# A change to a kernel

A Trainium2 kernel in raw Bass. Each change is traced through the code before it is run; then its result is given, and at the end why.

## The inputs

From the reference program:

~~~python
kernel_name = 'mk_early_fusion_embed_d1_tok_img768_r4_34a771'
~~~

The reference program's inputs, by name, type and shape:

~~~text
x: float32 [8, 3, 518, 518]
x_txt: int32 [8, 32]
L0_tok_conv_w: float32 [192, 3, 16, 16]
L0_tok_conv_b: float32 [192]
L0_tok_pos_table: float32 [1024, 192]
L0_txt_weight: float32 [192, 50257]
L0_attn_W_attn: float32 [192, 576]
L0_attn_b_attn: float32 [576]
L0_attn_P_q: float32 [192, 96]
L0_attn_P_k: float32 [192, 96]
L0_attn_P_v: float32 [192, 96]
L0_attn_W_back: float32 [96, 192]
L0_attn_W_proj: float32 [192, 192]
L0_attn_b_proj: float32 [192]
L0_ffn_w1: float32 [768, 192]
L0_ffn_g1: float32 [192]
L0_ffn_w2: float32 [192, 768]
L0_ffn_g2: float32 [768]
~~~

## The kernel

This version passes the check below. Parts that the changes do not touch are left out, as marked.

~~~python
from contextlib import ExitStack
import concourse.bass as bass
from concourse import mybir
F32 = mybir.dt.float32
BF16 = mybir.dt.bfloat16
I32 = mybir.dt.int32
ALU = mybir.AluOpType
ACT = mybir.ActivationFunctionType
AX_X = mybir.AxisListType.X
P = 128
B, C_IN, IMG, PATCH = 8, 3, 518, 16
SIDE = IMG // PATCH
NPATCH = SIDE * SIDE
NTXT = 32
S = NPATCH + NTXT
D, DC, H = 192, 96, 12
HD = DC // H
DH = D // 2
DFF = 768
KC = C_IN * PATCH * PATCH
KT = KC // P
NT = NPATCH // P
NTT = NT + 1
GRP = 4
W = GRP * P
HALVES = NT // GRP
NGRP = B * HALVES
TXT_TILES = B * NTXT // P
NPART = 6
KROWS = NPART * HD
MROW = 64
KALL = MROW + 3
VW = HD + 1
TOK = B * S
CT = TOK // P
FT = DFF // P
UPW = DFF // 2
NEG = -1.0e30
MAGIC = 1.5 * 2.0 ** 23
LN_EPS, RMS_EPS, Q_EPS = 1e-5, 1e-6, 1e-5
PARTS_Q = (0, 1, 2, 0, 1, 0)
PARTS_K = (0, 0, 0, 1, 1, 2)
def s2_chunks(j):
    left = S - P * j
    n = -(-left // 512)
    w = -(-left // (n * 32)) * 32
    return [(c * w, min(w, left - c * w)) for c in range(n)]
CHUNKS = [(j, a, w) for j in range(NTT) for a, w in s2_chunks(j)]
NS2 = len(CHUNKS)
DONE_AT = [max(n for n, c in enumerate(CHUNKS) if c[0] == j) + 1 for j in range(NTT)]
POFF = [sum(S - P * i for i in range(j)) for j in range(NTT)]
PCOLS = POFF[NT] + NTXT
S1_USES = [(i, 0, P * (i + 1)) for i in range(NT)] + [(NT, 0, NPATCH), (NT, NPATCH, NTXT)]
NS1 = len(S1_USES) + 2
RING2, RING3 = 2, 3
CONSTANTS = 7
NSETUP = 14
SUM_STEPS = 9 + NT + 2
WEIGHT_STEPS = SUM_STEPS + 16
FIRST, SECOND = 11, 9
NORM = 6
def early_fusion_kernel(nc, xT, idx, conv_w, conv_b, pos, emb, w_attn, p_q, p_k, p_v, w_back, w_proj, b_proj,
                        w1, g1, w2, g2, out):
    q_dram = nc.dram_tensor("q_stacked", (B, DC, NPART, S), BF16, kind="Internal").ap()
    k_dram = nc.dram_tensor("k_stacked", (B, DC, NPART, S), BF16, kind="Internal").ap()
    v_dram = nc.dram_tensor("v_tiles", (B, H, P, NTT, VW), F32, kind="Internal").ap()
    h_dram = nc.dram_tensor("embedded", (B, S, D), F32, kind="Internal").ap()
    h2_dram = nc.dram_tensor("attended", (TOK, D), F32, kind="Internal").ap()
    with ExitStack() as ctx:
        def sb(name, shape, dt=F32):
            return ctx.enter_context(nc.sbuf_tensor(name, shape, dt))
        def sem(name):
            return ctx.enter_context(nc.semaphore(name))
        psum = ctx.enter_context(nc.psum_tensor("psum", [P, 8, 512], F32))
        identf = sb("identf", [P, P])
        ident = sb("ident", [P, P], BF16)
        tri = sb("tri", [P, P], BF16)
        ones = sb("ones", [P, P])
# ... lines 79 to 84 left out
        wat = sb("wat", [DH, 6, D + 1])
        pqkv = sb("pqkv", [DH, 6, DC])
        wqkv = sb("wqkv", [DH + 1, 2, 3, DC])
        wbt = sb("wbt", [DH, 2, DC])
        wpj = sb("wpj", [DH, 2, D])
        wout = sb("wout", [DC + 1, D])
        w1f = sb("w1f", [DH, 2, DFF])
        w2f = sb("w2f", [P, FT, D])
        w1q = sb("w1q", [DH, 2, DFF], BF16)
# ... lines 94 to 107 left out
        zT = sb("zT", [DH + 1, 2, W])
        split = sb("split", [DC, 2, 3, W], BF16)
        rest = sb("rest", [DC, 2, W])
        vA = sb("vA", [P, H, GRP, VW])
        qs = sb("qs", [P, RING2, S], BF16)
        ks = sb("ks", [P, RING2, S], BF16)
        vs = sb("vs", [P, RING2, NTT, VW])
        pT = sb("pT", [P, RING2, PCOLS])
        nmax = sb("nmax", [P, NTT + 1])
        nmrest = sb("nmrest", [P, NTT])
        nmparts = sb("nmparts", [P, NTT, 3], BF16)
        rden = sb("rden", [P, NTT])
        cx = sb("cx", [P, NTT, DC])
        cxT = sb("cxT", [DC + 1, RING3, P])
        hB = sb("hB", [P, NTT, D])
        h2B = sb("h2B", [P, RING3, D])
        hC = sb("hC", [P, RING3, D])
# ... lines 125 to 139 left out
        setup_loaded = sem("setup_loaded")
        const_step = sem("const_step")
        weights_step = sem("weights_step")
# ... lines 143 to 154 left out
        qkv_loaded = [sem("qkv_loaded0"), sem("qkv_loaded1")]
        hB_loaded = sem("hB_loaded")
        s1_done, s1_read = sem("s1_done"), sem("s1_read")
        parts_step, parts_ready = sem("parts_step"), sem("parts_ready")
        s2_done, exp_done = sem("s2_done"), sem("exp_done")
        av_done, rden_ready, av_read = sem("av_done"), sem("rden_ready"), sem("av_read")
        cxT_done, cxT_copied = sem("cxT_done"), sem("cxT_copied")
        proj_done, h2_ready = sem("proj_done"), sem("h2_ready")
        h2_stored = [sem(f"h2_stored{i}") for i in range(RING3)]
        hC_loaded = [sem(f"hC_loaded{i}") for i in range(RING3)]
# ... lines 165 to 173 left out
        def own_wait(eng):
            eng.sem_inc(waits_met, 1)
# ... lines 176 to 185 left out
        def stage_b(eng, before, head_step, after):
            with eng.Fori(0, B) as b:
                before(b)
                with eng.Fori(0, H // 2 - 1) as pair:
                    for par in range(RING2):
                        head_step(b, pair, par, True)
                head_step(b, H // 2 - 1, 0, True)
                head_step(b, H // 2 - 1, 1, False)
                after(b)
# ... lines 195 to 197 left out
        vP = psum[:, 6, 0:GRP * DC].rearrange("p (t c) -> p t c", t=GRP)
        s1P = [psum[:, 2 * i:2 * i + 2, :].rearrange("p a b -> p (a b)") for i in range(RING2)]
        s2P = [psum[:, 4 + i, :] for i in range(RING3)]
        avP = psum[:, 7, 0:NTT * VW].rearrange("p (t c) -> p t c", t=NTT)
        cxTP = [psum[0:DC, 4 + i, 0:P] for i in range(RING3)]
        projP = [psum[:, i, 0:D] for i in range(RING3)]
        x1TP = psum[0:DH, 0, 0:P].bitcast(BF16).rearrange("p (a t) -> p a t", a=2)
        upP = psum[:, 1:3, 0:UPW]
        x2TP = psum[:, 3, 0:FT * P // 2].bitcast(BF16).rearrange("p (f t) -> p f t", f=FT)
        downP = psum[:, 4, 0:D]
        foldP = [psum[0:DH + 1, a, 0:3 * DC].rearrange("p (m c) -> p m c", m=3) for a in range(2)]
        woutP = psum[0:DC, 2, 0:D]
        wsumP = psum[:, 3, 0:2]
        @block.sync
        def _(sp):
            sp.dma_start(idx_sb[:], idx).then_inc(idx_loaded, 16)
            sp.dma_start(wat[:], w_attn).then_inc(setup_loaded, 16)
            sp.dma_start(pqkv[:, 0:2, :], p_q).then_inc(setup_loaded, 16)
            sp.dma_start(pqkv[:, 2:4, :], p_k).then_inc(setup_loaded, 16)
# ... lines 217 to 219 left out
            sp.dma_start(posb[:], pos).then_inc(setup_loaded, 16)
            sp.dma_start(convb[:], conv_b.partition_broadcast(P)).then_inc(setup_loaded, 16)
            sp.dma_start(g1b[:], g1.partition_broadcast(P)).then_inc(setup_loaded, 16)
            sp.dma_start(g2b[:], g2.partition_broadcast(P)).then_inc(setup_loaded, 16)
            sp.dma_start(wbt[:], w_back).then_inc(setup_loaded, 16)
            sp.dma_start(wpj[:], w_proj).then_inc(setup_loaded, 16)
            sp.dma_start(wout[DC:DC + 1, :], b_proj).then_inc(setup_loaded, 16)
            sp.dma_start(w1f[:], w1).then_inc(setup_loaded, 16)
            sp.dma_start(w2f[:], w2).then_inc(setup_loaded, 16)
            sp.dma_start(xt[:, 1], xT[1]).then_inc(x_loaded[1], 16)
            def store_group(g, b, half, tiles):
# ... lines 231 to 279 left out
            with sp.Fori(0, B) as b:
                sp.wait_ge(h2_ready, b * NTT + RING3)
                sp.dma_start(hB[:, 0:NT, :], h_dram[bass.ds(b, 1), 0:NPATCH, :].rearrange("a (t p) d -> (a p) t d", p=P)
                             ).then_inc(hB_loaded, 16)
                sp.dma_start(hB[0:NTXT, NT, :], h_dram[bass.ds(b, 1), NPATCH:S, :].rearrange("a t d -> (a t) d")
                             ).then_inc(hB_loaded, 16)
                with sp.Fori(0, H // 2) as pair:
                    for par in range(2):
                        head = pair * 2 + par
                        sp.wait_ge(av_done, b * H + head + 1)
                        sp.dma_start(qs[0:KROWS, par, :],
                                     q_dram[bass.ds(b, 1), bass.ds(head * HD, HD)].rearrange("a r s t -> (a r s) t")
                                     ).then_inc(qkv_loaded[par], 16)
                        sp.dma_start(ks[0:KROWS, par, :],
                                     k_dram[bass.ds(b, 1), bass.ds(head * HD, HD)].rearrange("a r s t -> (a r s) t")
                                     ).then_inc(qkv_loaded[par], 16)
                        sp.dma_start(vs[:, par, 0:NT, :],
                                     v_dram[bass.ds(b, 1), bass.ds(head, 1), :, 0:NT, :]
                                     .rearrange("a h p t c -> (a h p) t c")).then_inc(qkv_loaded[par], 16)
                        sp.dma_start(vs[0:NTXT, par, NT, :],
                                     v_dram[bass.ds(b, 1), bass.ds(head, 1), 0:NTXT, NT, :]
                                     .rearrange("a h p c -> (a h p) c")).then_inc(qkv_loaded[par], 16)
                for t in range(NTT):
                    rows = P if t < NT else NTXT
                    sp.wait_ge(h2_ready, b * NTT + t + 1 + RING3)
                    sp.dma_start(h2_dram[bass.ds(b * S + t * P, rows), :],
                                 h2B[0:rows, t % RING3, :]).then_inc(h2_stored[t % RING3], 16)
            for k in range(RING3):
                sp.wait_ge(h2_stored[k], 16 * (1 + B * NTT // RING3))
            def load_tile(row, k):
                sp.dma_start(hC[:, k, :], h2_dram[row, :]).then_inc(hC_loaded[k], 16)
# ... lines 311 to 325 left out
        def _(pool):
            for s, n in ((h_ready, RING2), (h_stored[0], 16), (h_stored[1], 16), (zT_done, 1), (zT_copied, 2), (v_done, 1),
                         (rest_ready, 2), (v_copied, 1), (qk_stored, 16 * 2 * NPART), (v_stored, 16),
                         (av_done, RING2), (s1_read, RING2), (exp_done, RING3), (av_read, 1), (cxT_done, 1),
                         (cxT_copied, RING3), (proj_done, RING3), (h2_ready, RING3), *((q, 16) for q in h2_stored),
                         *((q, 16) for q in out_stored), (x1T_done, 1), (x1T_copied, 1), (gelu_done, 1), (x2T_done, 1),
                         (x2T_copied, 1), (second_step, SECOND)):
                pool.sem_inc(s, n)
# ... lines 334 to 362 left out
                def link(m, ins):
                    ins.then_inc(norm_step, 1)
                    pool.wait_ge(norm_step, t * NORM + m)
# ... lines 366 to 387 left out
        def _(act):
            def group_a(g, tiles):
                cols = tiles * P
                act.wait_ge(zT_done, g + 2)
                act.wait_ge(v_done, g + 1)
                for a in range(2):
                    nc.scalar.copy(zT[0:DH, a, 0:cols], zTP[a][:, 0:cols]).then_inc(zT_copied, 1)
                act.wait_ge(qk_stored, g * (16 * 2 * NPART) + 16 * 2 * NPART)
                for which in range(2):
                    act.wait_ge(qk_done, g * 2 + which + 1)
                    nc.scalar.copy(split[:, which, 0, 0:cols], qkP[which][:, 0:cols]).then_inc(hi_ready, 1)
                act.wait_ge(v_done, g + 2)
                act.wait_ge(v_stored, g * 16 + 16)
                for t in range(tiles):
                    last = nc.scalar.copy(vA[:, :, t, 0:HD], vP[:, t, :].rearrange("p (h c) -> p h c", h=H))
                last.then_inc(v_copied, 1)
            act.wait_ge(weights_step, WEIGHT_STEPS)
            with act.Fori(0, NGRP) as g:
                group_a(g, GRP)
            group_a(NGRP, TXT_TILES)
            def exps(b, pair, par, following):
                seq = b * H + pair * 2 + par
                act.wait_ge(av_done, seq + 1)
                for n, (j, a, w) in enumerate(CHUNKS):
                    rows = P if j < NT else NTXT
                    act.wait_ge(s2_done, seq * NS2 + n + 1)
                    nc.scalar.activation(pT[0:rows, par, POFF[j] + a:POFF[j] + a + w], s2P[n % RING3][0:rows, 0:w],
                                         ACT.Exp).then_inc(exp_done, 1)
            def context_out(b):
                for t in range(NTT):
                    n = b * NTT + t
                    rows = P if t < NT else NTXT
                    act.wait_ge(cxT_done, n + 2)
                    act.wait_ge(proj_done, n + 1)
                    nc.scalar.copy(cxT[0:DC, t % RING3, 0:rows], cxTP[t % RING3][:, 0:rows]).then_inc(cxT_copied, 1)
            stage_b(act, lambda b: None, exps, context_out)
            def up_first(t, k, lap):
                act.wait_ge(x1T_done, t + 2)
                nc.scalar.copy(x1T[:], x1TP).then_inc(x1T_copied, 1)
                act.wait_ge(up_done, t + 1)
                act.wait_ge(first_step, t * FIRST + FIRST)
                nc.scalar.activation(gl[:, k, :].rearrange("p (a f) -> p a f", a=2), upP, ACT.Gelu,
                                     scale=stC[:, k, 13:14]).then_inc(gelu_done, 1)
            def down_second(t, k, lap):
                act.wait_ge(x2T_done, t + 2)
                nc.scalar.copy(x2T[:], x2TP).then_inc(x2T_copied, 1)
            stage_c(act, up_first, down_second)
        @block.vector
        def _(dve):
            count = [0]
            def link(ins):
                count[0] += 1
                ins.then_inc(weights_step, 1)
                dve.wait_ge(weights_step, count[0])
            for ap, value in ((ones[:], 1.0), (zT[DH:DH + 1, 1, :], 1.0), (vA[:, :, :, HD], 1.0), (cxT[DC:DC + 1], 1.0),
                              (qs[32:MROW], 0.0), (qs[MROW:96], 0.0), (ks[32:MROW], 0.0), (ks[MROW:96], 1.0),
                              (nmax[:], 0.0)):
                link(nc.vector.memset(ap, value))
            dve.wait_ge(setup_loaded, 16 * NSETUP)
            for t in range(NT):
                link(nc.vector.tensor_tensor(posb[:, t, :], posb[:, t, :], convb[:], ALU.add))
# ... lines 449 to 455 left out
                factor = HD ** -0.5 if m == 0 else 1.0
                for a in range(2):
                    link(nc.vector.tensor_scalar(wqkv[0:DH + a, a, m, :], foldP[a][0:DH + a, m, :], factor, None, ALU.mult))
            link(nc.vector.tensor_copy(wout[0:DC, :], woutP))
            link(nc.vector.tensor_scalar(wscale[:], wsumP, 1.0 / (D * DFF), Q_EPS, ALU.mult, ALU.max))
            link(nc.vector.reciprocal(winv[:], wscale[:]))
            link(nc.vector.tensor_scalar(wdq[:], wscale[:], 1.0 / 127.0, None, ALU.mult))
# ... lines 463 to 510 left out
            def maxima(seq):
                for u, (i, k0, w) in enumerate(S1_USES):
                    rows = P if i < NT else NTXT
                    col = i + (k0 > 0)
                    dve.wait_ge(s1_done, seq * NS1 + u + 1)
                    nc.vector.tensor_reduce(nmax[0:rows, col:col + 1], s1P[u % RING2][0:rows, 0:w], AX_X, ALU.max,
                                            negate=True).then_inc(s1_read, 1)
                dve.wait_ge(s1_read, seq * NS1 + len(S1_USES) + RING2)
                nc.vector.tensor_tensor(nmax[0:NTXT, NT:NTT], nmax[0:NTXT, NT:NTT], nmax[0:NTXT, NTT:NTT + 1], ALU.min
                                        ).then_inc(parts_step, 1)
                dve.wait_ge(parts_step, seq * 4 + 1)
                nc.vector.tensor_copy(nmparts[:, :, 0], nmax[:, 0:NTT]).then_inc(parts_step, 1)
                dve.wait_ge(parts_step, seq * 4 + 2)
                nc.vector.tensor_tensor(nmrest[:], nmax[:, 0:NTT], nmparts[:, :, 0], ALU.subtract).then_inc(parts_step, 1)
                dve.wait_ge(parts_step, seq * 4 + 3)
                nc.vector.tensor_copy(nmparts[:, :, 1], nmrest[:]).then_inc(parts_step, 1)
                dve.wait_ge(parts_step, seq * 4 + 4)
                nc.vector.tensor_tensor(nmparts[:, :, 2], nmrest[:], nmparts[:, :, 1], ALU.subtract
                                        ).then_inc(parts_ready, 1)
            def maxima_in(seq, par):
                dve.wait_ge(s1_done, seq * NS1 + NS1 - 1)
                nc.vector.tensor_copy(qs[MROW:KALL, par, 0:NPATCH], s1P[0][MROW:KALL, :]).then_inc(s1_read, 1)
                dve.wait_ge(s1_done, seq * NS1 + NS1)
                nc.vector.tensor_copy(qs[MROW:KALL, par, NPATCH:S], s1P[1][MROW:KALL, 0:NTXT]).then_inc(s1_read, 1)
            def head_step(b, pair, par, following):
                seq = b * H + pair * 2 + par
                if following:
                    maxima(seq + 1)
                av = avP
                dve.wait_ge(av_done, seq + 1 + RING2)
                nc.vector.reciprocal(rden[:, 0:NT], av[:, 0:NT, HD]).then_inc(rden_ready, 1)
                nc.vector.reciprocal(rden[0:NTXT, NT:NTT], av[0:NTXT, NT:NTT, HD]).then_inc(rden_ready, 1)
                dve.wait_ge(cxT_done, b * NTT + 1)
                dve.wait_ge(rden_ready, seq * 2 + 2)
                col = bass.ds((pair * 2 + par) * HD, HD)
                nc.vector.tensor_tensor(cx[:, 0:NT, col], av[:, 0:NT, 0:HD],
                                        rden[:, 0:NT].unsqueeze(2).to_broadcast([P, NT, HD]), ALU.mult)
                nc.vector.tensor_tensor(cx[0:NTXT, NT, col], av[0:NTXT, NT, 0:HD],
                                        rden[0:NTXT, NT:NTT].to_broadcast([NTXT, HD]), ALU.mult).then_inc(av_read, 1)
                if following:
                    maxima_in(seq + 1, 1 - par)
            def first_maxima(b):
                maxima(b * H)
                maxima_in(b * H, 0)
            def residual(b):
                dve.wait_ge(hB_loaded, b * 32 + 32)
                for t in range(NTT):
                    n = b * NTT + t
                    rows = P if t < NT else NTXT
                    dve.wait_ge(proj_done, n + 1 + RING3)
                    dve.wait_ge(h2_stored[t % RING3], (b * (NTT // RING3) + t // RING3) * 16 + 16)
                    nc.vector.tensor_tensor(h2B[0:rows, t % RING3, :], projP[t % RING3][0:rows], hB[0:rows, t, :], ALU.add
                                            ).then_inc(h2_ready, 1)
            stage_b(dve, first_maxima, head_step, residual)
            def quant_first(t, k, lap):
                s, h = stC[:, k, :], hC[:, k, :]
                base = t * FIRST
                def link(m, ins):
                    ins.then_inc(first_step, 1)
                    dve.wait_ge(first_step, base + m)
# ... lines 571 to 590 left out
                def link(m, ins):
                    ins.then_inc(second_step, 1)
                    dve.wait_ge(second_step, base + m)
# ... lines 594 to 613 left out
        def _(pe):
# ... lines 615 to 628 left out
            def group_a(g, half, lap, tiles):
                n0 = g * GRP
                if half is not None:
                    pe.wait_ge(x_loaded[half], lap * 16 + 16)
                    for t in range(tiles):
                        pe.wait_ge(h_ready, n0 + t + 1)
                        for k in range(KT):
                            last = mm(convP[t % RING2], xt[:, half, k, t * P:t * P + P], convw[:, k, :],
                                      start=k == 0, stop=k == KT - 1)
                        last.then_inc(conv_done, 1)
                pe.wait_ge(zT_copied, g * 2 + 2)
                for t in range(tiles):
                    pe.wait_ge(z_ready, n0 + t + 1)
                    for a in range(2):
                        last = nc.tensor.transpose(zTP[a][:, t * P:t * P + P], zA[:, t, a * DH:a * DH + DH], identf[:])
                last.then_inc(zT_done, 1)
                cols = tiles * P
                pe.wait_ge(zT_copied, g * 2 + 4)
                for which in range(2):
                    pe.wait_ge(rest_ready, g * 2 + which + 1)
                    for a in range(2):
                        last = mm(qkP[which][:, 0:cols], wqkv[0:DH + a, a, which, :], zT[0:DH + a, a, 0:cols],
                                  start=a == 0, stop=a == 1)
                    last.then_inc(qk_done, 1)
                pe.wait_ge(v_copied, g + 1)
                for t in range(tiles):
                    for a in range(2):
                        last = mm(vP[:, t, :], zT[0:DH + a, a, t * P:t * P + P], wqkv[0:DH + a, a, 2, :],
                                  start=a == 0, stop=a == 1)
                last.then_inc(v_done, 1)
# ... lines 659 to 662 left out
            def row_scores(seq, par, u):
                i, k0, w = S1_USES[u]
                rows = P if i < NT else NTXT
                place = s1P[u % RING2]
                pe.wait_ge(s1_read, seq * NS1 + u + 1)
                if rows < P:
                    own_wait(pe)
                diag = P * i - k0 if i < NT or k0 else None
                for c in range(0, w, 512):
                    cw = min(512, w - c)
                    last = mm(place[0:rows, c:c + cw], qs[0:KROWS, par, P * i:P * i + rows],
                              ks[0:KROWS, par, k0 + c:k0 + c + cw], start=True, stop=True, skip_group_check=True)
                    if diag is not None and c <= diag < c + cw:
                        last = mm(place[0:rows, diag:diag + rows], tri[0:rows, 0:rows], ident[0:rows, 0:rows],
                                  start=False, stop=True, skip_group_check=True)
                last.then_inc(s1_done, 1)
            def maxima_as_rows(seq):
                pe.wait_ge(parts_ready, seq + 1)
                pe.wait_ge(s1_read, seq * NS1 + NS1 - 1)
                for t in range(NT):
                    last = mm(s1P[0][MROW:KALL, P * t:P * t + P], nmparts[:, t, :], ident[:], start=True, stop=True)
                last.then_inc(s1_done, 1)
                pe.wait_ge(s1_read, seq * NS1 + NS1)
                own_wait(pe)
                mm(s1P[1][MROW:KALL, 0:NTXT], nmparts[0:NTXT, NT, :], ident[0:NTXT, 0:NTXT], start=True, stop=True
                   ).then_inc(s1_done, 1)
            def row_pass(seq, par):
                for u in range(len(S1_USES)):
                    row_scores(seq, par, u)
                maxima_as_rows(seq)
            def first_maxima(b):
                pe.wait_ge(qkv_loaded[0], b * (64 * (H // 2)) + 64)
                row_pass(b * H, 0)
            def head_step(b, pair, par, following):
                seq = b * H + pair * 2 + par
                def times_v(j):
                    pe.wait_ge(exp_done, seq * NS2 + DONE_AT[j] + RING3)
                    keys = P if j < NT else NTXT
                    if keys < P:
                        own_wait(pe)
                    for i in range(j, NTT):
                        rows = P if i < NT else NTXT
                        col = POFF[j] + P * (i - j)
                        last = mm(avP[0:rows, i, :], pT[0:keys, par, col:col + rows], vs[0:keys, par, j, :],
                                  start=(j == 0 and i == 0), stop=(i == j), skip_group_check=True)
                    if j == NT:
                        last.then_inc(av_done, 1)
                pe.wait_ge(s1_read, seq * NS1 + NS1 + RING2)
                if following:
                    lap = b * (H // 2) + pair + par
                    pe.wait_ge(qkv_loaded[1 - par], lap * 64 + 64)
                pe.wait_ge(av_read, seq + 1)
                n = 0
                for j in range(NTT):
                    keys = P if j < NT else NTXT
                    for a, w in s2_chunks(j):
                        place = s2P[n % RING3]
                        pe.wait_ge(exp_done, seq * NS2 + n + 1)
                        if keys < P:
                            own_wait(pe)
                        last = mm(place[0:keys, 0:w], ks[0:KALL, par, P * j:P * j + keys],
                                  qs[0:KALL, par, P * j + a:P * j + a + w], start=True, stop=True, skip_group_check=True)
                        if a == 0:
                            last = mm(place[0:keys, 0:keys], ident[0:keys, 0:keys], tri[0:keys, 0:keys],
                                      start=False, stop=True, skip_group_check=True)
                        last.then_inc(s2_done, 1)
                        n += 1
                    if following:
                        row_scores(seq + 1, 1 - par, j)
                        if j == NT:
                            row_scores(seq + 1, 1 - par, j + 1)
                    if j:
                        times_v(j - 1)
                times_v(NT)
                if following:
                    maxima_as_rows(seq + 1)
            def project(b):
                pe.wait_ge(av_read, b * H + H + 1)
                for t in range(NTT):
                    n = b * NTT + t
                    rows = P if t < NT else NTXT
                    pe.wait_ge(cxT_copied, n + 1)
                    if rows < P:
                        own_wait(pe)
                    nc.tensor.transpose(cxTP[t % RING3][:, 0:rows], cx[0:rows, t, :], identf[0:rows, 0:rows]
                                        ).then_inc(cxT_done, 1)
                    pe.wait_ge(h2_ready, n + 1)
                    pe.wait_ge(cxT_copied, n + 1 + RING3)
                    mm(projP[t % RING3][0:rows], cxT[:, t % RING3, 0:rows], wout[:], start=True, stop=True
                       ).then_inc(proj_done, 1)
                pe.wait_ge(h2_ready, b * NTT + NTT + RING3)
            stage_b(pe, first_maxima, head_step, project)
            def up_first(t, k, lap):
# ... lines 756 to 778 left out
def kernel(**inputs):
# ... lines 780 to 783 left out
    def tiles(x, rows):
        return np.ascontiguousarray(x.reshape(x.shape[0] // rows, rows, -1).transpose(1, 0, 2))
    side = SIDE * PATCH
    patches = a["x"][:, :, :side, :side].reshape(B, C_IN, SIDE, PATCH, SIDE, PATCH)
    patches = patches.transpose(1, 3, 5, 0, 2, 4).reshape(KT, P, NGRP, W)
    pos_ids = patch_positions()
    arrays = {
        "xT": np.ascontiguousarray(patches.transpose(2, 1, 0, 3)),
        "idx": np.ascontiguousarray(a["x_txt"].reshape(TXT_TILES, P).T),
        "conv_w": tiles(a["L0_tok_conv_w"].reshape(D, KC).T, P),
# ... lines 794 to 797 left out
        "p_q": tiles(a["L0_attn_P_q"], DH),
        "p_k": tiles(a["L0_attn_P_k"], DH),
        "p_v": tiles(a["L0_attn_P_v"], DH),
        "w_back": tiles(a["L0_attn_W_back"].T, DH),
        "w_proj": tiles(a["L0_attn_W_proj"], DH),
        "b_proj": a["L0_attn_b_proj"].reshape(1, D),
        "w1": tiles(a["L0_ffn_w1"].T, DH),
        "g1": a["L0_ffn_g1"],
        "w2": tiles(a["L0_ffn_w2"].T, P),
        "g2": a["L0_ffn_g2"],
    }
    nc = bacc.Bacc("TRN2", target_bir_lowering=False, num_devices=1)
    args = [nc.dram_tensor(f"in_{name}", x.shape, mybir.dt.from_np(x.dtype), kind="ExternalInput").ap()
            for name, x in arrays.items()]
    args.append(nc.dram_tensor("out_tokens", (TOK, D), F32, kind="ExternalOutput").ap())
# ... lines 813 to 815 left out
def patch_positions():
    import numpy as np
    boundaries = np.arange(1.0 / SIDE, 1.0, 1.0 / SIDE, dtype=np.float32)
    frac = np.arange(0.0, 1.0 - 1e-06, 1.0 / SIDE, dtype=np.float32)
    at = np.searchsorted(boundaries, frac, side="right")
    return (at[:, None] * SIDE + at).reshape(-1)
~~~

## The check

Each version is built for the chip and then run in the instruction-level simulator with its race detector on. The run must end, and the outputs must be finite and agree with the reference within bounds. A version can fail by a data race, a semaphore race, a deadlock, NaN or inf, wrong values, a read of memory that it has not written, or a refusal by the build. The simulator fills memory that was never written with NaN and refuses most reads of bytes that still belong to an earlier tile. The race detector takes semaphore waits and drains, with what follows from them, as order. Queue order serves between TensorE's matmuls and transposes, except in the row-tile case below; on another engine it does not order a compute instruction's write after an earlier compute instruction's read, whatever the distance. It also counts as data races, when nothing orders them, two engines on one PSUM bank and 32-partition quadrant, reads included; two matmuls from different row tiles of one tiling mode into one bank and quadrant; and two Pool instructions in which different Q7 cores both read or both write the same 16 partitions, the cores being counted from each operand's start partition. A wait on an engine's compute instruction covers its earlier compute instructions. Most reads of SBUF or PSUM bytes last written under another tensor's name are refused, padding included.

## Change 1, to the kernel above

~~~diff
--- before.py
+++ after.py
@@ -45,25 +45,30 @@
     n = -(-left // 512)
     w = -(-left // (n * 32)) * 32
     return [(c * w, min(w, left - c * w)) for c in range(n)]
-CHUNKS = [(j, a, w) for j in range(NTT) for a, w in s2_chunks(j)]
+ORDER = range(NT, -1, -1)
+CHUNKS = [(j, a, w) for j in ORDER for a, w in s2_chunks(j)]
 NS2 = len(CHUNKS)
 DONE_AT = [max(n for n, c in enumerate(CHUNKS) if c[0] == j) + 1 for j in range(NTT)]
 POFF = [sum(S - P * i for i in range(j)) for j in range(NTT)]
 PCOLS = POFF[NT] + NTXT
 S1_USES = [(i, 0, P * (i + 1)) for i in range(NT)] + [(NT, 0, NPATCH), (NT, NPATCH, NTXT)]
 NS1 = len(S1_USES) + 2
+S1_AT = [2, 1, 1, 1, 1, 1, 1, 2]
+RUNS = [(0, 512), (512, 512), (NPATCH, NTXT)]
+CR = H * VW
 RING2, RING3 = 2, 3
 CONSTANTS = 7
-NSETUP = 14
+NSETUP = 16
 SUM_STEPS = 9 + NT + 2
 WEIGHT_STEPS = SUM_STEPS + 16
 FIRST, SECOND = 11, 9
 NORM = 6
 def early_fusion_kernel(nc, xT, idx, conv_w, conv_b, pos, emb, w_attn, p_q, p_k, p_v, w_back, w_proj, b_proj,
-                        w1, g1, w2, g2, out):
+                        sum_rows, row_of_ones, w1, g1, w2, g2, out):
     q_dram = nc.dram_tensor("q_stacked", (B, DC, NPART, S), BF16, kind="Internal").ap()
     k_dram = nc.dram_tensor("k_stacked", (B, DC, NPART, S), BF16, kind="Internal").ap()
     v_dram = nc.dram_tensor("v_tiles", (B, H, P, NTT, VW), F32, kind="Internal").ap()
+    c_dram = nc.dram_tensor("context", (B, CR, S), F32, kind="Internal").ap()
     h_dram = nc.dram_tensor("embedded", (B, S, D), F32, kind="Internal").ap()
     h2_dram = nc.dram_tensor("attended", (TOK, D), F32, kind="Internal").ap()
     with ExitStack() as ctx:
@@ -85,9 +90,9 @@
         wat = sb("wat", [DH, 6, D + 1])
         pqkv = sb("pqkv", [DH, 6, DC])
         wqkv = sb("wqkv", [DH + 1, 2, 3, DC])
-        wbt = sb("wbt", [DH, 2, DC])
+        wbt = sb("wbt", [DH, 2, CR])
         wpj = sb("wpj", [DH, 2, D])
-        wout = sb("wout", [DC + 1, D])
+        wout = sb("wout", [CR + 1, D])
         w1f = sb("w1f", [DH, 2, DFF])
         w2f = sb("w2f", [P, FT, D])
         w1q = sb("w1q", [DH, 2, DFF], BF16)
@@ -116,9 +121,11 @@
         nmax = sb("nmax", [P, NTT + 1])
         nmrest = sb("nmrest", [P, NTT])
         nmparts = sb("nmparts", [P, NTT, 3], BF16)
-        rden = sb("rden", [P, NTT])
-        cx = sb("cx", [P, NTT, DC])
-        cxT = sb("cxT", [DC + 1, RING3, P])
+        av = sb("av", [96, RING2, 512])
+        cx = sb("cx", [CR, S])
+        sumrow = sb("sumrow", [CR, CR])
+        rden = sb("rden", [CR, S])
+        cxn = sb("cxn", [CR + 1, S])
         hB = sb("hB", [P, NTT, D])
         h2B = sb("h2B", [P, RING3, D])
         hC = sb("hC", [P, RING3, D])
@@ -157,8 +164,11 @@
         s1_done, s1_read = sem("s1_done"), sem("s1_read")
         parts_step, parts_ready = sem("parts_step"), sem("parts_ready")
         s2_done, exp_done = sem("s2_done"), sem("exp_done")
-        av_done, rden_ready, av_read = sem("av_done"), sem("rden_ready"), sem("av_read")
-        cxT_done, cxT_copied = sem("cxT_done"), sem("cxT_copied")
+        maxT_done, maxT_in = sem("maxT_done"), sem("maxT_in")
+        av_done, av_read = sem("av_done"), sem("av_read")
+        cx_placed = [sem("cx_placed0"), sem("cx_placed1")]
+        cx_loaded = sem("cx_loaded")
+        sums_done, rden_ready, cxn_ready = sem("sums_done"), sem("rden_ready"), sem("cxn_ready")
         proj_done, h2_ready = sem("proj_done"), sem("h2_ready")
         h2_stored = [sem(f"h2_stored{i}") for i in range(RING3)]
         hC_loaded = [sem(f"hC_loaded{i}") for i in range(RING3)]
@@ -198,15 +208,15 @@
         vP = psum[:, 6, 0:GRP * DC].rearrange("p (t c) -> p t c", t=GRP)
         s1P = [psum[:, 2 * i:2 * i + 2, :].rearrange("p a b -> p (a b)") for i in range(RING2)]
         s2P = [psum[:, 4 + i, :] for i in range(RING3)]
-        avP = psum[:, 7, 0:NTT * VW].rearrange("p (t c) -> p t c", t=NTT)
-        cxTP = [psum[0:DC, 4 + i, 0:P] for i in range(RING3)]
+        avP = psum[0:96, 7, :]
+        sumsP = [psum[0:CR, 4 + i, 0:S // 3] for i in range(RING3)]
         projP = [psum[:, i, 0:D] for i in range(RING3)]
         x1TP = psum[0:DH, 0, 0:P].bitcast(BF16).rearrange("p (a t) -> p a t", a=2)
         upP = psum[:, 1:3, 0:UPW]
         x2TP = psum[:, 3, 0:FT * P // 2].bitcast(BF16).rearrange("p (f t) -> p f t", f=FT)
         downP = psum[:, 4, 0:D]
         foldP = [psum[0:DH + 1, a, 0:3 * DC].rearrange("p (m c) -> p m c", m=3) for a in range(2)]
-        woutP = psum[0:DC, 2, 0:D]
+        woutP = psum[0:CR, 2, 0:D]
         wsumP = psum[:, 3, 0:2]
         @block.sync
         def _(sp):
@@ -223,7 +233,9 @@
             sp.dma_start(g2b[:], g2.partition_broadcast(P)).then_inc(setup_loaded, 16)
             sp.dma_start(wbt[:], w_back).then_inc(setup_loaded, 16)
             sp.dma_start(wpj[:], w_proj).then_inc(setup_loaded, 16)
-            sp.dma_start(wout[DC:DC + 1, :], b_proj).then_inc(setup_loaded, 16)
+            sp.dma_start(wout[CR:CR + 1, :], b_proj).then_inc(setup_loaded, 16)
+            sp.dma_start(sumrow[:], sum_rows).then_inc(setup_loaded, 16)
+            sp.dma_start(cxn[CR:CR + 1, :], row_of_ones).then_inc(setup_loaded, 16)
             sp.dma_start(w1f[:], w1).then_inc(setup_loaded, 16)
             sp.dma_start(w2f[:], w2).then_inc(setup_loaded, 16)
             sp.dma_start(xt[:, 1], xT[1]).then_inc(x_loaded[1], 16)
@@ -283,22 +295,34 @@
                              ).then_inc(hB_loaded, 16)
                 sp.dma_start(hB[0:NTXT, NT, :], h_dram[bass.ds(b, 1), NPATCH:S, :].rearrange("a t d -> (a t) d")
                              ).then_inc(hB_loaded, 16)
-                with sp.Fori(0, H // 2) as pair:
+                def load_head(head, par):
+                    sp.wait_ge(av_done, b * H + head + 1)
+                    for ring, dram in ((qs, q_dram), (ks, k_dram)):
+                        sp.dma_start(ring[0:KROWS, par, :],
+                                     dram[bass.ds(b, 1), bass.ds(head * HD, HD)].rearrange("a r s t -> (a r s) t")
+                                     ).then_inc(qkv_loaded[par], 16)
+                    sp.dma_start(vs[:, par, 0:NT, :],
+                                 v_dram[bass.ds(b, 1), bass.ds(head, 1), :, 0:NT, :]
+                                 .rearrange("a h p t c -> (a h p) t c")).then_inc(qkv_loaded[par], 16)
+                    sp.dma_start(vs[0:NTXT, par, NT, :],
+                                 v_dram[bass.ds(b, 1), bass.ds(head, 1), 0:NTXT, NT, :]
+                                 .rearrange("a h p c -> (a h p) c")).then_inc(qkv_loaded[par], 16)
+                def place_context(head, par):
+                    sp.wait_ge(av_read, b * H + head + 2)
+                    for r, (q0, w) in enumerate(RUNS):
+                        sp.dma_start(c_dram[bass.ds(b, 1), bass.ds(head * VW, VW), q0:q0 + w].rearrange("a r t -> (a r) t"),
+                                     av[32 * r:32 * r + VW, par, 0:w]).then_inc(cx_placed[par], 16)
+                load_head(0, 0)
+                load_head(1, 1)
+                with sp.Fori(0, H // 2 - 1) as pair:
                     for par in range(2):
-                        head = pair * 2 + par
-                        sp.wait_ge(av_done, b * H + head + 1)
-                        sp.dma_start(qs[0:KROWS, par, :],
-                                     q_dram[bass.ds(b, 1), bass.ds(head * HD, HD)].rearrange("a r s t -> (a r s) t")
-                                     ).then_inc(qkv_loaded[par], 16)
-                        sp.dma_start(ks[0:KROWS, par, :],
-                                     k_dram[bass.ds(b, 1), bass.ds(head * HD, HD)].rearrange("a r s t -> (a r s) t")
-                                     ).then_inc(qkv_loaded[par], 16)
-                        sp.dma_start(vs[:, par, 0:NT, :],
-                                     v_dram[bass.ds(b, 1), bass.ds(head, 1), :, 0:NT, :]
-                                     .rearrange("a h p t c -> (a h p) t c")).then_inc(qkv_loaded[par], 16)
-                        sp.dma_start(vs[0:NTXT, par, NT, :],
-                                     v_dram[bass.ds(b, 1), bass.ds(head, 1), 0:NTXT, NT, :]
-                                     .rearrange("a h p c -> (a h p) c")).then_inc(qkv_loaded[par], 16)
+                        load_head(pair * 2 + par + 2, par)
+                        place_context(pair * 2 + par, par)
+                place_context(H - 2, 0)
+                place_context(H - 1, 1)
+                for par in range(2):
+                    sp.wait_ge(cx_placed[par], b * (48 * (H // 2)) + 48 * (H // 2) + 48)
+                sp.dma_start(cx[:], c_dram[bass.ds(b, 1)].rearrange("a r t -> (a r) t")).then_inc(cx_loaded, 16)
                 for t in range(NTT):
                     rows = P if t < NT else NTXT
                     sp.wait_ge(h2_ready, b * NTT + t + 1 + RING3)
@@ -326,8 +350,8 @@
         def _(pool):
             for s, n in ((h_ready, RING2), (h_stored[0], 16), (h_stored[1], 16), (zT_done, 1), (zT_copied, 2), (v_done, 1),
                          (rest_ready, 2), (v_copied, 1), (qk_stored, 16 * 2 * NPART), (v_stored, 16),
-                         (av_done, RING2), (s1_read, RING2), (exp_done, RING3), (av_read, 1), (cxT_done, 1),
-                         (cxT_copied, RING3), (proj_done, RING3), (h2_ready, RING3), *((q, 16) for q in h2_stored),
+                         (av_done, RING2), (s1_read, RING2), (maxT_in, 2), (exp_done, RING3), (av_read, 1), (cx_placed[0], 48), (cx_placed[1], 48),
+                         (sums_done, 3), (rden_ready, 3), (cxn_ready, 3), (proj_done, NTT), (h2_ready, RING3), *((q, 16) for q in h2_stored),
                          *((q, 16) for q in out_stored), (x1T_done, 1), (x1T_copied, 1), (gelu_done, 1), (x2T_done, 1),
                          (x2T_copied, 1), (second_step, SECOND)):
                 pool.sem_inc(s, n)
@@ -405,6 +429,11 @@
             with act.Fori(0, NGRP) as g:
                 group_a(g, GRP)
             group_a(NGRP, TXT_TILES)
+            def maxima_in(seq, par):
+                act.wait_ge(maxT_done, seq * 2 + 1)
+                nc.scalar.copy(qs[MROW:KALL, par, 0:NPATCH], s1P[0][MROW:KALL, :]).then_inc(maxT_in, 1)
+                act.wait_ge(maxT_done, seq * 2 + 2)
+                nc.scalar.copy(qs[MROW:KALL, par, NPATCH:S], s1P[1][MROW:KALL, 0:NTXT]).then_inc(maxT_in, 1)
             def exps(b, pair, par, following):
                 seq = b * H + pair * 2 + par
                 act.wait_ge(av_done, seq + 1)
@@ -413,14 +442,13 @@
                     act.wait_ge(s2_done, seq * NS2 + n + 1)
                     nc.scalar.activation(pT[0:rows, par, POFF[j] + a:POFF[j] + a + w], s2P[n % RING3][0:rows, 0:w],
                                          ACT.Exp).then_inc(exp_done, 1)
-            def context_out(b):
-                for t in range(NTT):
-                    n = b * NTT + t
-                    rows = P if t < NT else NTXT
-                    act.wait_ge(cxT_done, n + 2)
-                    act.wait_ge(proj_done, n + 1)
-                    nc.scalar.copy(cxT[0:DC, t % RING3, 0:rows], cxTP[t % RING3][:, 0:rows]).then_inc(cxT_copied, 1)
-            stage_b(act, lambda b: None, exps, context_out)
+                if following:
+                    maxima_in(seq + 1, 1 - par)
+                act.wait_ge(av_done, seq + 1 + RING2)
+                act.wait_ge(cx_placed[par], (b * (H // 2) + pair) * 48 + 48)
+                nc.scalar.copy(av[:, par, :], avP).then_inc(av_read, 1)
+            act.wait_ge(weights_step, WEIGHT_STEPS)
+            stage_b(act, lambda b: maxima_in(b * H, 0), exps, lambda b: None)
             def up_first(t, k, lap):
                 act.wait_ge(x1T_done, t + 2)
                 nc.scalar.copy(x1T[:], x1TP).then_inc(x1T_copied, 1)
@@ -439,7 +467,7 @@
                 count[0] += 1
                 ins.then_inc(weights_step, 1)
                 dve.wait_ge(weights_step, count[0])
-            for ap, value in ((ones[:], 1.0), (zT[DH:DH + 1, 1, :], 1.0), (vA[:, :, :, HD], 1.0), (cxT[DC:DC + 1], 1.0),
+            for ap, value in ((ones[:], 1.0), (zT[DH:DH + 1, 1, :], 1.0), (vA[:, :, :, HD], 1.0), (psum[:, 7, :], 0.0),
                               (qs[32:MROW], 0.0), (qs[MROW:96], 0.0), (ks[32:MROW], 0.0), (ks[MROW:96], 1.0),
                               (nmax[:], 0.0)):
                 link(nc.vector.memset(ap, value))
@@ -456,7 +484,7 @@
                 factor = HD ** -0.5 if m == 0 else 1.0
                 for a in range(2):
                     link(nc.vector.tensor_scalar(wqkv[0:DH + a, a, m, :], foldP[a][0:DH + a, m, :], factor, None, ALU.mult))
-            link(nc.vector.tensor_copy(wout[0:DC, :], woutP))
+            link(nc.vector.tensor_copy(wout[0:CR, :], woutP))
             link(nc.vector.tensor_scalar(wscale[:], wsumP, 1.0 / (D * DFF), Q_EPS, ALU.mult, ALU.max))
             link(nc.vector.reciprocal(winv[:], wscale[:]))
             link(nc.vector.tensor_scalar(wdq[:], wscale[:], 1.0 / 127.0, None, ALU.mult))
@@ -515,7 +543,7 @@
                     dve.wait_ge(s1_done, seq * NS1 + u + 1)
                     nc.vector.tensor_reduce(nmax[0:rows, col:col + 1], s1P[u % RING2][0:rows, 0:w], AX_X, ALU.max,
                                             negate=True).then_inc(s1_read, 1)
-                dve.wait_ge(s1_read, seq * NS1 + len(S1_USES) + RING2)
+                dve.wait_ge(s1_read, seq * len(S1_USES) + len(S1_USES) + RING2)
                 nc.vector.tensor_tensor(nmax[0:NTXT, NT:NTT], nmax[0:NTXT, NT:NTT], nmax[0:NTXT, NTT:NTT + 1], ALU.min
                                         ).then_inc(parts_step, 1)
                 dve.wait_ge(parts_step, seq * 4 + 1)
@@ -527,41 +555,29 @@
                 dve.wait_ge(parts_step, seq * 4 + 4)
                 nc.vector.tensor_tensor(nmparts[:, :, 2], nmrest[:], nmparts[:, :, 1], ALU.subtract
                                         ).then_inc(parts_ready, 1)
-            def maxima_in(seq, par):
-                dve.wait_ge(s1_done, seq * NS1 + NS1 - 1)
-                nc.vector.tensor_copy(qs[MROW:KALL, par, 0:NPATCH], s1P[0][MROW:KALL, :]).then_inc(s1_read, 1)
-                dve.wait_ge(s1_done, seq * NS1 + NS1)
-                nc.vector.tensor_copy(qs[MROW:KALL, par, NPATCH:S], s1P[1][MROW:KALL, 0:NTXT]).then_inc(s1_read, 1)
-            def head_step(b, pair, par, following):
-                seq = b * H + pair * 2 + par
+            def next_maxima(b, pair, par, following):
                 if following:
-                    maxima(seq + 1)
-                av = avP
-                dve.wait_ge(av_done, seq + 1 + RING2)
-                nc.vector.reciprocal(rden[:, 0:NT], av[:, 0:NT, HD]).then_inc(rden_ready, 1)
-                nc.vector.reciprocal(rden[0:NTXT, NT:NTT], av[0:NTXT, NT:NTT, HD]).then_inc(rden_ready, 1)
-                dve.wait_ge(cxT_done, b * NTT + 1)
-                dve.wait_ge(rden_ready, seq * 2 + 2)
-                col = bass.ds((pair * 2 + par) * HD, HD)
-                nc.vector.tensor_tensor(cx[:, 0:NT, col], av[:, 0:NT, 0:HD],
-                                        rden[:, 0:NT].unsqueeze(2).to_broadcast([P, NT, HD]), ALU.mult)
-                nc.vector.tensor_tensor(cx[0:NTXT, NT, col], av[0:NTXT, NT, 0:HD],
-                                        rden[0:NTXT, NT:NTT].to_broadcast([NTXT, HD]), ALU.mult).then_inc(av_read, 1)
-                if following:
-                    maxima_in(seq + 1, 1 - par)
-            def first_maxima(b):
-                maxima(b * H)
-                maxima_in(b * H, 0)
-            def residual(b):
+                    maxima(b * H + pair * 2 + par + 1)
+            def normalise(b):
+                for c in range(3):
+                    n = b * 3 + c
+                    cols = slice(c * (S // 3), (c + 1) * (S // 3))
+                    dve.wait_ge(sums_done, n + 1 + 3)
+                    nc.vector.reciprocal(rden[:, cols], sumsP[c]).then_inc(rden_ready, 1)
+                    dve.wait_ge(rden_ready, n + 1 + 3)
+                    if c == 0:
+                        dve.wait_ge(proj_done, b * NTT + NTT)
+                    nc.vector.tensor_tensor(cxn[0:CR, cols], cx[:, cols], rden[:, cols], ALU.mult
+                                            ).then_inc(cxn_ready, 1)
                 dve.wait_ge(hB_loaded, b * 32 + 32)
                 for t in range(NTT):
                     n = b * NTT + t
                     rows = P if t < NT else NTXT
-                    dve.wait_ge(proj_done, n + 1 + RING3)
+                    dve.wait_ge(proj_done, n + 1 + NTT)
                     dve.wait_ge(h2_stored[t % RING3], (b * (NTT // RING3) + t // RING3) * 16 + 16)
                     nc.vector.tensor_tensor(h2B[0:rows, t % RING3, :], projP[t % RING3][0:rows], hB[0:rows, t, :], ALU.add
                                             ).then_inc(h2_ready, 1)
-            stage_b(dve, first_maxima, head_step, residual)
+            stage_b(dve, lambda b: maxima(b * H), next_maxima, normalise)
             def quant_first(t, k, lap):
                 s, h = stC[:, k, :], hC[:, k, :]
                 base = t * FIRST
@@ -664,7 +680,9 @@
                 i, k0, w = S1_USES[u]
                 rows = P if i < NT else NTXT
                 place = s1P[u % RING2]
-                pe.wait_ge(s1_read, seq * NS1 + u + 1)
+                pe.wait_ge(s1_read, seq * len(S1_USES) + u + 1)
+                if u < RING2:
+                    pe.wait_ge(maxT_in, seq * 2 + u + 1)
                 if rows < P:
                     own_wait(pe)
                 diag = P * i - k0 if i < NT or k0 else None
@@ -678,42 +696,41 @@
                 last.then_inc(s1_done, 1)
             def maxima_as_rows(seq):
                 pe.wait_ge(parts_ready, seq + 1)
-                pe.wait_ge(s1_read, seq * NS1 + NS1 - 1)
                 for t in range(NT):
                     last = mm(s1P[0][MROW:KALL, P * t:P * t + P], nmparts[:, t, :], ident[:], start=True, stop=True)
-                last.then_inc(s1_done, 1)
-                pe.wait_ge(s1_read, seq * NS1 + NS1)
-                own_wait(pe)
+                last.then_inc(maxT_done, 1)
                 mm(s1P[1][MROW:KALL, 0:NTXT], nmparts[0:NTXT, NT, :], ident[0:NTXT, 0:NTXT], start=True, stop=True
-                   ).then_inc(s1_done, 1)
-            def row_pass(seq, par):
-                for u in range(len(S1_USES)):
-                    row_scores(seq, par, u)
-                maxima_as_rows(seq)
+                   ).then_inc(maxT_done, 1)
             def first_maxima(b):
                 pe.wait_ge(qkv_loaded[0], b * (64 * (H // 2)) + 64)
-                row_pass(b * H, 0)
+                for u in range(len(S1_USES)):
+                    row_scores(b * H, 0, u)
+                maxima_as_rows(b * H)
             def head_step(b, pair, par, following):
                 seq = b * H + pair * 2 + par
+                started = [False] * len(RUNS)
                 def times_v(j):
                     pe.wait_ge(exp_done, seq * NS2 + DONE_AT[j] + RING3)
                     keys = P if j < NT else NTXT
-                    if keys < P:
+                    if j == NT:
+                        pe.wait_ge(av_read, seq + 1)
                         own_wait(pe)
-                    for i in range(j, NTT):
-                        rows = P if i < NT else NTXT
-                        col = POFF[j] + P * (i - j)
-                        last = mm(avP[0:rows, i, :], pT[0:keys, par, col:col + rows], vs[0:keys, par, j, :],
-                                  start=(j == 0 and i == 0), stop=(i == j), skip_group_check=True)
-                    if j == NT:
-                        last.then_inc(av_done, 1)
-                pe.wait_ge(s1_read, seq * NS1 + NS1 + RING2)
+                    for r, (q0, w) in enumerate(RUNS):
+                        lo = max(P * j, q0)
+                        if lo >= q0 + w:
+                            continue
+                        col = POFF[j] + lo - P * j
+                        last = mm(avP[32 * r:32 * r + VW, lo - q0:w], vs[0:keys, par, j, :],
+                                  pT[0:keys, par, col:col + q0 + w - lo], start=not started[r], stop=True,
+                                  skip_group_check=True)
+                        started[r] = True
+                    return last
+                pe.wait_ge(maxT_in, seq * 2 + 2 + 2)
                 if following:
                     lap = b * (H // 2) + pair + par
                     pe.wait_ge(qkv_loaded[1 - par], lap * 64 + 64)
-                pe.wait_ge(av_read, seq + 1)
-                n = 0
-                for j in range(NTT):
+                n, u = 0, 0
+                for step_n, j in enumerate(ORDER):
                     keys = P if j < NT else NTXT
                     for a, w in s2_chunks(j):
                         place = s2P[n % RING3]
@@ -727,28 +744,28 @@
                                       start=False, stop=True, skip_group_check=True)
                         last.then_inc(s2_done, 1)
                         n += 1
-                    if following:
-                        row_scores(seq + 1, 1 - par, j)
-                        if j == NT:
-                            row_scores(seq + 1, 1 - par, j + 1)
-                    if j:
-                        times_v(j - 1)
-                times_v(NT)
+                    if following and step_n < len(S1_AT):
+                        for _ in range(S1_AT[step_n]):
+                            row_scores(seq + 1, 1 - par, u)
+                            u += 1
+                    if step_n:
+                        times_v(ORDER[step_n - 1])
                 if following:
                     maxima_as_rows(seq + 1)
+                times_v(0).then_inc(av_done, 1)
             def project(b):
-                pe.wait_ge(av_read, b * H + H + 1)
+                pe.wait_ge(cx_loaded, b * 16 + 16)
+                for c in range(3):
+                    n = b * 3 + c
+                    pe.wait_ge(rden_ready, n + 1)
+                    mm(sumsP[c], sumrow[:], cx[:, c * (S // 3):(c + 1) * (S // 3)], start=True, stop=True
+                       ).then_inc(sums_done, 1)
+                pe.wait_ge(cxn_ready, b * 3 + 3 + 3)
                 for t in range(NTT):
                     n = b * NTT + t
                     rows = P if t < NT else NTXT
-                    pe.wait_ge(cxT_copied, n + 1)
-                    if rows < P:
-                        own_wait(pe)
-                    nc.tensor.transpose(cxTP[t % RING3][:, 0:rows], cx[0:rows, t, :], identf[0:rows, 0:rows]
-                                        ).then_inc(cxT_done, 1)
                     pe.wait_ge(h2_ready, n + 1)
-                    pe.wait_ge(cxT_copied, n + 1 + RING3)
-                    mm(projP[t % RING3][0:rows], cxT[:, t % RING3, 0:rows], wout[:], start=True, stop=True
+                    mm(projP[t % RING3][0:rows], cxn[:, P * t:P * t + rows], wout[:], start=True, stop=True
                        ).then_inc(proj_done, 1)
                 pe.wait_ge(h2_ready, b * NTT + NTT + RING3)
             stage_b(pe, first_maxima, head_step, project)
@@ -787,6 +804,12 @@
     patches = a["x"][:, :, :side, :side].reshape(B, C_IN, SIDE, PATCH, SIDE, PATCH)
     patches = patches.transpose(1, 3, 5, 0, 2, 4).reshape(KT, P, NGRP, W)
     pos_ids = patch_positions()
+    w_back = np.zeros((D, H, VW), np.float32)
+    w_back[:, :, 0:HD] = a["L0_attn_W_back"].T.reshape(D, H, HD)
+    sum_rows = np.zeros((H, VW, H, VW), np.float32)
+    for h in range(H):
+        sum_rows[h, HD, h, :] = 1.0
+    sum_rows = sum_rows.reshape(CR, CR)
     arrays = {
         "xT": np.ascontiguousarray(patches.transpose(2, 1, 0, 3)),
         "idx": np.ascontiguousarray(a["x_txt"].reshape(TXT_TILES, P).T),
@@ -798,9 +821,11 @@
         "p_q": tiles(a["L0_attn_P_q"], DH),
         "p_k": tiles(a["L0_attn_P_k"], DH),
         "p_v": tiles(a["L0_attn_P_v"], DH),
-        "w_back": tiles(a["L0_attn_W_back"].T, DH),
+        "w_back": tiles(w_back.reshape(D, CR), DH),
         "w_proj": tiles(a["L0_attn_W_proj"], DH),
         "b_proj": a["L0_attn_b_proj"].reshape(1, D),
+        "sum_rows": sum_rows,
+        "row_of_ones": np.ones((1, S), np.float32),
         "w1": tiles(a["L0_ffn_w1"].T, DH),
         "g1": a["L0_ffn_g1"],
         "w2": tiles(a["L0_ffn_w2"].T, P),
~~~

### Trace

1. Hunks in order.
 - Constants: `ORDER` runs 8 down to 0; `CHUNKS` follows it; `S1_AT`, `RUNS`, `CR` = 108 are new; `NSETUP` becomes 16. `NS1 = len(S1_USES) + 2` is a context line.
 - Arguments and DRAM: `sum_rows`, `row_of_ones`, `c_dram`.
 - SBUF: `wbt` and `wout` widen to `CR`; `av`, `cx`, `sumrow`, `rden`, `cxn` are new or reshaped; `cxT` goes.
 - Semaphores: `maxT_done`, `maxT_in`, `cx_placed`, `cx_loaded`, `sums_done`, `cxn_ready` arrive; the `cxT` pair goes.
 - PSUM: `avP` is bank 7, partitions 0-95; `sumsP` is banks 4-6; `woutP` has 108 rows.
 - SP: two setup loads added; head loads are one pair ahead; `place_context` stores `av`; `cx` is loaded.
 - Pool: initial counts change.
 - ACT: takes `maxima_in` and the `avP` copy; `context_out` goes.
 - DVE: memsets bank 7; one `s1_read` wait changes stride; `maxima_in` and `head_step` go; `normalise` arrives.
 - PE: the `s1_read` stride changes; `maxima_as_rows` signals `maxT_done`; `times_v` is transposed; `project` is rewritten.
 - Host: padded `w_back`, `sum_rows`, ones.

2. Sizes. S = 1056, NT = 8, NTT = 9, H = 12, VW = 9, CR = 108. `S1_USES` has 8 + 2 = 10 entries. `S1_AT` sums to 2+6+2 = 10, so every score use is issued. NS1 = 12. S // 3 = 352, and 352 fp32 fit a bank. The chunk counts by j are 3, 2, 2, 2, 2, 1, 1, 1, 1, so NS2 = 15.

3. Space. `cx`, `rden`, `cxn` take 4224 bytes each, `av` 4096 and `sumrow` 432 per partition, about 12 KiB net after the removals. Some allocations are unseen, so the total cannot be formed. The printed ones (`pT` at 39168 is the largest) leave a wide margin below 208 KiB.

4. Setup counts. Two loads are added on `setup_loaded`, and 14 + 2 = 16 equals `NSETUP`. The DVE memset list keeps nine entries, with `psum[:, 7, :]` in place of `cxT`, so `WEIGHT_STEPS` still matches. That memset is fp32 to PSUM, which VectorE may write, and it gives the 96-partition copy of `avP` written bytes. The lines that multiply `wbt` into `woutP` are left out.

5. Transposed AV. Does accumulation survive the reversed order? For j = 8, only r = 2 is touched: `avP[64:73, 0:32]`, start true. For j = 7, r = 1 has lo = 896, columns 384 to 511 with start true, and r = 2 accumulates. For j = 6, r = 1 covers 256 to 511 with start false: 256 to 383 have clear bits and overwrite, the rest add. The Trainium skill says a starting matmul clears the bank's bits only in the quadrants it writes, so r = 0, 1, 2 in quadrants 0, 1, 2 are independent. At j = 3, r = 0 starts at lo = 384. The arithmetic is right.

6. `av` traffic. `av_read` starts at 1; PE waits seq + 1 before its first write of bank 7, and ACT adds one after each copy. `place_context` waits `b*H + head + 2`, which is the copy of that head. `cx_placed` starts at 48 and ACT waits `(b*6 + pair)*48 + 48`: 48 at pair 0, 96 at pair 1, after three stores. These counts close. Head loads: `load_head(2, 0)` waits `av_done` ≥ 3, that is 2 initial plus head 0, so the ring half is free.

7. Maxima as rows, PE to ACT. PE waits `parts_ready` ≥ seq + 1, then writes partitions 64-66 of banks 0-1 and then of bank 2. The removed waits were on `s1_read`; `parts_ready` follows the DVE's `s1_read` wait for all ten reductions, so the old scores have been read. ACT waits `maxT_done` 1 and 2 for seq 0. `maxT_in` starts at 2, ends seq 0 at 4, and `head_step` waits `seq*2 + 2 + 2` = 4. Closed.

8. The score ring, seq 0. The producer ends with `last.then_inc(s1_done, 1)` in `row_scores`. The two further `s1_done` increments in `maxima_as_rows` have become `maxT_done`. So `s1_done` gains 10 per seq, not 12. `s1_read` gains 10 per seq too. PE now waits `seq * len(S1_USES) + u + 1`, stride 10.
 The DVE consumer is the context line `dve.wait_ge(s1_done, seq * NS1 + u + 1)`. Does stride 12 still work? For seq 0 the targets are 1 to 10, and PE supplies exactly 10. The next wait, `s1_read` ≥ 0 + 10 + 2 = 12, is met by 2 initial plus 10. Seq 0 passes.

9. The score ring, seq 1 (b = 0, pair 0, par 0, `following` true). `s1_done` = 10 and `s1_read` = 12. PE at step_n 0 issues the j = 8 chunk, then two `row_scores`: u = 0 needs `s1_read` ≥ 11 and `maxT_in` ≥ 3; u = 1 needs 12 and 4. Both are met, and `s1_done` becomes 12.
 DVE runs `maxima(1)`: u = 0 waits `s1_done` ≥ 1*12 + 0 + 1 = 13. The value is 12, so DVE stops.
 PE at step_n 1 issues the j = 7 chunk and then u = 2, which waits `s1_read` ≥ 10 + 2 + 1 = 13. That needs one reduction of seq 1, which DVE has not started. PE stops at 12.

10. Can anything else raise either count? The Pool list seeds `s1_read` by 2 and has no `s1_done`. The ACT `maxima_in` now increments `maxT_in`, no longer `s1_read`. PE is an in-order stream at its waits, so no later `row_scores` can pass. DVE is likewise held. ACT completes the two chunks' exponentials and waits for `s2_done` of the third; SP waits for an `av_done` that never comes. The cycle is closed on every schedule.

11. Could an earlier fault be met? Before seq 1 the new accesses include the setup memset and loads, the ACT copies into `qs[64:67]`, and the seq 0 scores. ACT's copies follow the `qs` memset through `act.wait_ge(weights_step, WEIGHT_STEPS)`, and the loads touch only rows 0 to 47. The text maxima matmul lost its `own_wait`, but it goes to bank 2 while the preceding matmuls go to banks 0 and 1, and earlier bank 2 work is covered by `parts_ready`. Nothing printed fails sooner.

12. Remaining places. `project` waits `cx_loaded` b*16 + 16, then three sum matmuls with `rden_ready` seeded at 3; `proj_done` seeded at 9 matches `n + 1 + NTT`. The `sum_rows` matrix puts a one at row h*9 + 8 for all nine columns of head h, so each row is divided by its own denominator. These are sound but are not reached.

13. Weighing. The finding is the producer of `s1_done` reduced to 10 per head while the DVE wait still strides by 12. It is certain from the second head of the first batch: DVE wants 13 at 12, and PE wants `s1_read` 13 at 12. The forecast is a hang, ahead of any possible later fault.

Verdict before the run: it deadlocks (chance of passing: 2 in 100).

### Result

The version deadlocked.

~~~text
DeadlockException: Deadlock detected!
simulate(): machine quiescent with 11 timeline(s) still parked — deadlock:
  Core 0: PE waits for DVE, DVE waits for PE.
  The program has branches, so an instruction said to be still to come may never run.
  Core 0: PE is stuck at I-2923 (Matmult, kernel.py:691): s1_read (Sem132) is 12 and must be >= 13. DVE I-1770 (TensorReduce, kernel.py:544) adds 1 on each pass of its loop, and DVE is stuck in that loop at I-1847; 39 more instructions would add to it.
  Core 0: DVE is stuck at I-1847 (TensorReduce, kernel.py:544): s1_done (Sem131) is 12 and must be >= 13. PE I-2795 (Matmult, kernel.py:694) adds 1 on each pass of its loop, and PE is stuck in that loop at I-2923; 39 more instructions would add to it.
  Core 0: ACT is stuck at I-1106 (Activation, kernel.py:443): s2_done (Sem135) is 2 and must be >= 3. PE I-2892 (Matmult, kernel.py:743) adds 1 on each pass of its loop, and PE is stuck in that loop at I-2923; 59 more instructions would add to it.
  Core 0: PL is stuck at I-781 (EventSemaphore, just before kernel.py:392): first_step (Sem155) is 0 and must be >= 2. DVE I-2140 (BNStats, kernel.py:588) woul
~~~

## Trying a fix

Steps 8 and 9 found this: DVE at kernel.py:544 wants `s1_done` 13 at 12, PE at 691 wants `s1_read` 13 at 12. The DVE wait must stride by `len(S1_USES)`, the producer's 10 per head; no other printed wait still strides by `NS1`.

~~~diff
--- before.py
+++ after.py
@@ -541,5 +541,5 @@
                     rows = P if i < NT else NTXT
                     col = i + (k0 > 0)
-                    dve.wait_ge(s1_done, seq * NS1 + u + 1)
+                    dve.wait_ge(s1_done, seq * len(S1_USES) + u + 1)
                     nc.vector.tensor_reduce(nmax[0:rows, col:col + 1], s1P[u % RING2][0:rows, 0:w], AX_X, ALU.max,
                                             negate=True).then_inc(s1_read, 1)
~~~

With stride 10 the first reduction of seq 1 waits for 11 while PE has supplied 12, so the reduction runs and `s1_read` reaches 13 for PE. Each later reduction still waits for exactly its own score. The patch adds no space and no semaphore. The risk lies in what the hang hid: the `av` copies and the context round trip through `c_dram`. Their printed counts close, so a pass is likely. Chance of passing: 85 in 100.

The patched version passed the check.

The pass confirms that the DVE wait was the fault and that the text maxima matmul without its `own_wait`, the `av` copies and the `c_dram` round trip raise no fault in the simulator; the patched version was not run on a chip. The patch cures the fault, adds no order and gives up no part of the change. `NS1` is left without a printed use, still 12, and could be dropped if the left-out lines do not use it.

## Why change 1 failed

The deciding rule is in the code: a wait blocks until its count arrives, so a wait whose stride per head is above the increments that the producer makes per head is in the end never met. A smaller stride does not block, but then the count no longer shows that this head's own score is there. In the kernel before the change, `maxima_as_rows` supplied the other two `s1_done` increments, which made stride 12 true. A chip would hang too (not run), since by the Trainium skill's architecture page engines synchronise only through semaphores, and nothing else raises these.

The trace in hindsight. The forecast was right. Steps 8 to 10 decided it, and they hold. ACT's halt also matches step 10: two chunks issued, the third awaited.

Steps 3 and 4 rested partly on left-out allocations and on the fold lines that write `woutP`.

The deadlocked run settled the stride, but it stopped before the places that step 12 called "sound". The run of the patched version reached them and passed, which bears out the counts there in the simulator.

To carry over. When a change moves increments from one semaphore to another, recount the increments per pass of the old one and check every remaining wait's stride against that count, including constants left as context lines.
